# Re-placing the small SBUF scratch tensors around the loop, outer and tail regions of a decoder kernel

A Trainium2 kernel in raw Bass, reviewed for correctness before it was run.

## The reference

~~~python
import numpy as np
import jax
import jax.numpy as jnp
def _softmax(x, axis=-1):
    return jax.nn.softmax(x, axis=axis)
def _gelu(x):
    return jax.nn.gelu(x, approximate=True)
def _silu(x):
    return jax.nn.silu(x)
def _sigmoid(x):
    return jax.nn.sigmoid(x)
def _layernorm(x, axis=-1, eps=1e-05):
    m = jnp.mean(x, axis=axis, keepdims=True)
    v = jnp.var(x, axis=axis, keepdims=True)
    return (x - m) / jnp.sqrt(v + eps)
def _scatter_add(tgt, idx, src, axis=0):
    return tgt.at[idx].add(src)
def _segment_sum(src, seg, n):
    return jax.ops.segment_sum(src, seg, n)
kernel_name = 'mk_decoder_preln_d1_seqx_r8_41138e'
def setup_inputs(seed: int=0):
    np.random.seed(seed)
    _w = jnp.asarray
    def _rec_inputs():
        import jax
        import jax.numpy as jnp
        _rk = jax.random.key(seed)
        x = -0.0003929 + 0.9999 * jax.random.normal(jax.random.fold_in(_rk, 1), (32, 64, 512), jnp.float32)
        _lenS = 64 - jax.random.randint(jax.random.fold_in(_rk, 7), (32,), 0, max(1, 64 // 4) + 1, jnp.int32)
        _lenS2 = 64 - jax.random.randint(jax.random.fold_in(_rk, 8), (32,), 0, max(1, 64 // 4) + 1, jnp.int32)
        _ctx_1024P = jax.random.normal(jax.random.fold_in(_rk, 11), (32, 16, 128), jnp.float32)
        _ctx_1024c = jax.random.dirichlet(jax.random.fold_in(_rk, 511), 0.3 * jnp.ones((16,), jnp.float32), (32, 64))
        _ctx_1024t = jnp.einsum('bsk,bkd->bsd', _ctx_1024c, _ctx_1024P)
        _ctx_1024t = _ctx_1024t * jax.lax.rsqrt(jnp.mean(jnp.square(_ctx_1024t)) + 1e-12) * 0.953939
        ctx_1024 = -1.39393e-06 + 0.999914 * (_ctx_1024t + 0.3 * jax.random.normal(jax.random.fold_in(_rk, 611), (32, 64, 128), jnp.float32))
        _validS = jnp.arange(64)[None, :] < _lenS[:, None]
        _validS2 = jnp.arange(64)[None, :] < _lenS2[:, None]
        _causal = jnp.tril(jnp.ones((64, 64), dtype=bool))
        mask_SxS2_ff0 = jnp.where(jnp.ones((64, 64), dtype=bool), 0.0, -1000000000.0).astype(jnp.float32)
        return (x, ctx_1024, mask_SxS2_ff0)
    x, ctx_1024, mask_SxS2_ff0 = _rec_inputs()
    def _L0_attn_setup():
        import jax, jax.numpy as jnp
        import numpy as np
        B_, L_, HID = (1, 256, 512)
        H, P, N, G, K, CS = (128, 64, 128, 8, 4, 32)
        INTER = H * P
        CONV = INTER + 2 * G * N
        PROJ = INTER + CONV + H
        GS = INTER // G
        EPS = 1e-05
        def _ssd(x, A, Bm, Cm, Dp, dt, dt_bias):
            b, l = x.shape[:2]
            nc = l // CS
            dt = jax.nn.softplus(dt + dt_bias)
            dt = jnp.clip(dt, 0.0, None)
            dA = dt * A
            rep = H // G
            Bh = jnp.repeat(Bm, rep, axis=2)
            Ch = jnp.repeat(Cm, rep, axis=2)
            xc = x.reshape(b, nc, CS, H, P)
            Bc = Bh.reshape(b, nc, CS, H, N)
            Cc = Ch.reshape(b, nc, CS, H, N)
            dtc = dt.reshape(b, nc, CS, H)
            cum = jnp.cumsum(dA.reshape(b, nc, CS, H), axis=2)
            Ldec = jnp.exp(cum[:, :, :, None, :] - cum[:, :, None, :, :])
            mask = jnp.tril(jnp.ones((CS, CS), bool))
            Ldec = jnp.where(mask[None, None, :, :, None], Ldec, 0.0)
            scores = jnp.einsum('bcihn,bcjhn->bcijh', Cc, Bc) * Ldec * dtc[:, :, None, :, :]
            y_intra = jnp.einsum('bcijh,bcjhp->bcihp', scores, xc)
            dlast = jnp.exp(cum[:, :, -1:, :] - cum)
            states = jnp.einsum('bcjh,bcjhn,bcjhp->bchpn', dtc * dlast, Bc, xc)
            cdec = jnp.exp(cum[:, :, -1, :])
            def step(s, inp):
                st, dc = inp
                return (dc[:, :, None, None] * s + st, s)
            s0 = jnp.zeros((b, H, P, N), x.dtype)
            _, prev = jax.lax.scan(step, s0, (jnp.moveaxis(states, 1, 0), jnp.moveaxis(cdec, 1, 0)))
            prev = jnp.moveaxis(prev, 0, 1)
            y_inter = jnp.einsum('bcihn,bchpn->bcihp', Cc * jnp.exp(cum)[..., None], prev)
            y = (y_intra + y_inter).reshape(b, l, H, P) + Dp[None, None, :, None] * x
            return y
        key = jax.random.key(seed)
        ks = jax.random.split(key, 5)
        s = 0.02
        return {'input_states': jax.random.normal(ks[0], (B_, L_, HID), jnp.float32), 'in_proj_w': jax.random.normal(ks[1], (PROJ, HID), jnp.float32) * s, 'conv_w': jax.random.normal(ks[2], (CONV, 1, K), jnp.float32) * 0.2, 'conv_b': jnp.zeros((CONV,), jnp.float32), 'dt_bias': jnp.ones((H,), jnp.float32), 'A_log': jnp.log(jnp.arange(1, H + 1, dtype=jnp.float32)), 'D': jnp.ones((H,), jnp.float32), 'norm_w': jnp.ones((INTER,), jnp.float32), 'out_w': jax.random.normal(ks[3], (HID, INTER), jnp.float32) * s}
    _L0_attn_all = _L0_attn_setup()
    _L0_attn_in = {k: v for k, v in _L0_attn_all.items() if k in ('in_proj_w', 'conv_w', 'conv_b', 'dt_bias', 'A_log', 'D', 'norm_w', 'out_w')}
    del _L0_attn_all
    def _L0_xattn_setup():
        import math
        import jax, jax.numpy as jnp
        import numpy as np
        N_HEADS = 32
        N_KV_HEADS = 8
        N_REP = N_HEADS // N_KV_HEADS
        HEAD_DIM = 512 // N_HEADS
        key = jax.random.key(seed)
        kq, kk, kv = jax.random.split(key, 3)
        B, S, T = (2, 256, 256)
        q = jax.random.normal(kq, (B, S, N_HEADS * HEAD_DIM), dtype=jnp.float32)
        k = jax.random.normal(kk, (B, T, N_KV_HEADS * HEAD_DIM), dtype=jnp.float32)
        v = jax.random.normal(kv, (B, T, N_KV_HEADS * HEAD_DIM), dtype=jnp.float32)
        mask = jnp.zeros((S, T), dtype=jnp.float32)
        return {'q': q, 'k': k, 'v': v, 'start_pos': 0, 'mask': mask}
    _L0_xattn_all = _L0_xattn_setup()
    _L0_xattn_in = {k: v for k, v in _L0_xattn_all.items() if k in ()}
    del _L0_xattn_all
    def _L0_ffn_setup():
        import jax, jax.numpy as jnp
        import numpy as np
        LORA_R = 16
        SCALE = 16.0 / np.sqrt(16.0)
        NUM_EXPERTS = 4
        TOP_K = 2
        IN_F = 512
        OUT_F = 512
        key = jax.random.key(seed)
        k_x, k_a, k_b, k_r = jax.random.split(key, 4)
        x = jax.random.normal(k_x, (2, 256, IN_F), dtype=jnp.float32)
        A = jax.random.normal(k_a, (NUM_EXPERTS, LORA_R, IN_F), dtype=jnp.float32) * (1.0 / np.sqrt(IN_F))
        B = jax.random.normal(k_b, (NUM_EXPERTS, OUT_F, LORA_R), dtype=jnp.float32) * 0.02
        Wr = jax.random.normal(k_r, (NUM_EXPERTS, IN_F), dtype=jnp.float32) * 0.02
        return {'x': x, 'A': A, 'B': B, 'Wr': Wr}
    _L0_ffn_all = _L0_ffn_setup()
    _L0_ffn_in = {k: v for k, v in _L0_ffn_all.items() if k in ('A', 'B', 'Wr')}
    del _L0_ffn_all
    return {'x': x, 'ctx_1024': ctx_1024, 'mask_SxS2_ff0': mask_SxS2_ff0, 'L0_attn_in_proj_w': _L0_attn_in['in_proj_w'], 'L0_attn_conv_w': _L0_attn_in['conv_w'], 'L0_attn_conv_b': _L0_attn_in['conv_b'], 'L0_attn_dt_bias': _L0_attn_in['dt_bias'], 'L0_attn_A_log': _L0_attn_in['A_log'], 'L0_attn_D': _L0_attn_in['D'], 'L0_attn_norm_w': _L0_attn_in['norm_w'], 'L0_attn_out_w': _L0_attn_in['out_w'], 'L0_ffn_A': _L0_ffn_in['A'], 'L0_ffn_B': _L0_ffn_in['B'], 'L0_ffn_Wr': _L0_ffn_in['Wr']}
def reference(x, ctx_1024, mask_SxS2_ff0, L0_attn_in_proj_w, L0_attn_conv_w, L0_attn_conv_b, L0_attn_dt_bias, L0_attn_A_log, L0_attn_D, L0_attn_norm_w, L0_attn_out_w, L0_ffn_A, L0_ffn_B, L0_ffn_Wr):
    import jax
    import jax.numpy as jnp
    def _L0_attn_ref(input_states, in_proj_w, conv_w, conv_b, dt_bias, A_log, D, norm_w, out_w):
        import jax, jax.numpy as jnp
        import numpy as np
        B_, L_, HID = (1, 256, 512)
        H, P, N, G, K, CS = (128, 64, 128, 8, 4, 32)
        INTER = H * P
        CONV = INTER + 2 * G * N
        PROJ = INTER + CONV + H
        GS = INTER // G
        EPS = 1e-05
        def _ssd(x, A, Bm, Cm, Dp, dt, dt_bias):
            b, l = x.shape[:2]
            nc = l // CS
            dt = jax.nn.softplus(dt + dt_bias)
            dt = jnp.clip(dt, 0.0, None)
            dA = dt * A
            rep = H // G
            Bh = jnp.repeat(Bm, rep, axis=2)
            Ch = jnp.repeat(Cm, rep, axis=2)
            xc = x.reshape(b, nc, CS, H, P)
            Bc = Bh.reshape(b, nc, CS, H, N)
            Cc = Ch.reshape(b, nc, CS, H, N)
            dtc = dt.reshape(b, nc, CS, H)
            cum = jnp.cumsum(dA.reshape(b, nc, CS, H), axis=2)
            Ldec = jnp.exp(cum[:, :, :, None, :] - cum[:, :, None, :, :])
            mask = jnp.tril(jnp.ones((CS, CS), bool))
            Ldec = jnp.where(mask[None, None, :, :, None], Ldec, 0.0)
            scores = jnp.einsum('bcihn,bcjhn->bcijh', Cc, Bc) * Ldec * dtc[:, :, None, :, :]
            y_intra = jnp.einsum('bcijh,bcjhp->bcihp', scores, xc)
            dlast = jnp.exp(cum[:, :, -1:, :] - cum)
            states = jnp.einsum('bcjh,bcjhn,bcjhp->bchpn', dtc * dlast, Bc, xc)
            cdec = jnp.exp(cum[:, :, -1, :])
            def step(s, inp):
                st, dc = inp
                return (dc[:, :, None, None] * s + st, s)
            s0 = jnp.zeros((b, H, P, N), x.dtype)
            _, prev = jax.lax.scan(step, s0, (jnp.moveaxis(states, 1, 0), jnp.moveaxis(cdec, 1, 0)))
            prev = jnp.moveaxis(prev, 0, 1)
            y_inter = jnp.einsum('bcihn,bchpn->bcihp', Cc * jnp.exp(cum)[..., None], prev)
            y = (y_intra + y_inter).reshape(b, l, H, P) + Dp[None, None, :, None] * x
            return y
        b, l, _ = input_states.shape
        proj = input_states @ in_proj_w.T
        gate = proj[..., :INTER]
        xBC = proj[..., INTER:INTER + CONV]
        dt = proj[..., INTER + CONV:]
        xin = jnp.moveaxis(xBC, 1, 2)
        conv = jax.lax.conv_general_dilated(xin, conv_w, (1,), [(K - 1, 0)], dimension_numbers=('NCH', 'OIH', 'NCH'), feature_group_count=CONV)
        xBC = jax.nn.silu(jnp.moveaxis(conv, 1, 2) + conv_b)
        hs = xBC[..., :INTER].reshape(b, l, H, P)
        Bm = xBC[..., INTER:INTER + G * N].reshape(b, l, G, N)
        Cm = xBC[..., INTER + G * N:].reshape(b, l, G, N)
        A = -jnp.exp(A_log)
        y = _ssd(hs, A, Bm, Cm, D, dt, dt_bias).reshape(b, l, INTER)
        g = y * jax.nn.silu(gate)
        gg = g.reshape(b, l, G, GS)
        var = jnp.mean(gg * gg, axis=-1, keepdims=True)
        g = (gg * jax.lax.rsqrt(var + EPS)).reshape(b, l, INTER) * norm_w
        return g @ out_w.T
    def _L0_xattn_ref(q, k, v, start_pos, mask):
        import math
        import jax, jax.numpy as jnp
        import numpy as np
        N_HEADS = 32
        N_KV_HEADS = 8
        N_REP = N_HEADS // N_KV_HEADS
        HEAD_DIM = 512 // N_HEADS
        b, s, _ = q.shape
        t = k.shape[1]
        xq = q.reshape(b, s, N_KV_HEADS, N_REP, HEAD_DIM)
        xk = k.reshape(b, t, N_KV_HEADS, HEAD_DIM)
        xv = v.reshape(b, t, N_KV_HEADS, HEAD_DIM)
        scores = jnp.einsum('bsgrd,btgd->bgrst', xq, xk) / math.sqrt(HEAD_DIM)
        scores = scores + mask
        probs = jax.nn.softmax(scores.astype(jnp.float32), axis=-1).astype(q.dtype)
        out = jnp.einsum('bgrst,btgd->bsgrd', probs, xv)
        return out.reshape(b, s, N_HEADS * HEAD_DIM)
    def _L0_ffn_ref(x, A, B, Wr):
        import jax, jax.numpy as jnp
        import numpy as np
        LORA_R = 16
        SCALE = 16.0 / np.sqrt(16.0)
        NUM_EXPERTS = 4
        TOP_K = 2
        IN_F = 512
        OUT_F = 512
        orig_shape = x.shape
        flat = x.reshape(-1, orig_shape[-1])
        logits = flat @ Wr.T
        topk_vals, topk_idx = jax.lax.top_k(logits, TOP_K)
        T = flat.shape[0]
        neg_inf = jnp.finfo(logits.dtype).min
        sparse = jnp.full_like(logits, neg_inf)
        rows = jnp.arange(T)[:, None]
        sparse = sparse.at[rows, topk_idx].set(topk_vals)
        gates = jax.nn.softmax(sparse, axis=-1)
        mid = jnp.einsum('tf,erf->ter', flat, A)
        all_deltas = jnp.einsum('ter,eor->teo', mid, B) * SCALE
        delta = jnp.sum(gates[:, :, None] * all_deltas, axis=1)
        return delta.reshape(*orig_shape[:-1], -1)
    x = x + _L0_attn_ref(_layernorm(x, axis=-1), L0_attn_in_proj_w, L0_attn_conv_w, L0_attn_conv_b, L0_attn_dt_bias, L0_attn_A_log, L0_attn_D, L0_attn_norm_w, L0_attn_out_w)
    x = x + _L0_xattn_ref(_layernorm(x, axis=-1), ctx_1024, ctx_1024, 0, mask_SxS2_ff0)
    x = x + _L0_ffn_ref(_layernorm(x, axis=-1), L0_ffn_A, L0_ffn_B, L0_ffn_Wr)
    return x
_drawn_inputs = setup_inputs
def setup_inputs(seed=0):
    import zlib
    import numpy as np
    out = dict(_drawn_inputs(seed))
    spreads = {'mask_SxS2_ff0': (0.0, 0.8),
     'L0_attn_conv_b': (0.0, 0.1),
     'L0_attn_dt_bias': (1.0, 0.6),
     'L0_attn_D': (1.0, 0.2),
     'L0_attn_norm_w': (1.0, 0.2)}
    factors = {'L0_attn_A_log': 8.0}
    for name, (base, spread) in spreads.items():
        noise = np.random.default_rng([zlib.crc32(name.encode()), seed]).standard_normal(out[name].shape)
        drawn = base * np.exp(spread * noise) if base else spread * noise
        out[name] = jnp.asarray(drawn.astype(out[name].dtype))
    for name, factor in factors.items():
        out[name] = (out[name] * factor).astype(out[name].dtype)
    return out
~~~

## The kernel before

This version passed the check below.

Parts that the change does not touch are left out, as marked.

~~~python
import numpy as np
import concourse.bass as bass
from concourse import mybir
from collections import namedtuple
from contextlib import ExitStack
P = 128
NSEQ, SEQ, HID = 32, 64, 512
TOKENS = NSEQ * SEQ
KT = HID // P
HEADS, HDIM, NSTATE, GROUPS, TAPS = 128, 64, 128, 8, 4
INTER = HEADS * HDIM
HPG = HEADS // GROUPS
CPG = INTER // GROUPS // P
TB = 512
NTB = TOKENS // TB
SPB = TB // SEQ
QT = TB // P
ITERS = NTB * GROUPS
UNITS = 2 + 2 * CPG
CONVS = 2 + CPG
PARAMS = 5 * CONVS + CPG
KV, REP, HD = 8, 4, 16
EXPERTS, RANK = 4, 16
LORA_SCALE = 16.0 / 16.0 ** 0.5
MIDW = EXPERTS * RANK
NTILE = TOKENS // P
ORDER = ["B", "C"] + [f"{kind}{c}" for c in range(CPG) for kind in "XG"]
CONV_ORDER = [u for u in ORDER if u[0] != "G"]
RAW_W, RAW_O = 5, 2
RING_W, RING_O = 6, 4
GATES = 3
SUMS = CPG - 1
def decoder_kernel(nc, x, ctxv, amask, wt, wdt, owt, params, dtb, alog, ffa, ffb,
                   ident, c_mask, c_bd, c_v2, c_eq, out):
    F32, F32R = mybir.dt.float32, mybir.dt.float32r
    ACT, ALU, AX = mybir.ActivationFunctionType, mybir.AluOpType, mybir.AxisListType
    CUM = nc.dram_tensor("cum_scr", [NTB, 2, HEADS, QT, SEQ], F32, kind="Internal").ap()
    WS = nc.dram_tensor("ws_scr", [GROUPS, UNITS, P, 2 * KT * P], F32, kind="Internal").ap()
    OWS = nc.dram_tensor("ows_scr", [GROUPS, CPG, P, 2 * HID], F32, kind="Internal").ap()
    outer = ExitStack()
    with outer:
        def alloc(stack):
            def sb(name, shape, dt=F32, align=None):
                wide = 4 * int(np.prod(shape[1:])) >= 256
                return stack.enter_context(nc.sbuf_tensor(name, shape, dt, align_bytes=align or (64 if wide else 32)))
            return sb
        def sem(name):
            return outer.enter_context(nc.semaphore(name))
        sb = alloc(outer)
        id_sb = sb("id_sb", [P, P])
        half_neg = sb("half_neg", [P, QT])
        ones = sb("ones", [P, 1])
        am = sb("am", [P, SEQ])
        bd = sb("bd", [P, KV // 2])
        v2m = sb("v2m", [P, P])
        eq = sb("eq", [P, EXPERTS * EXPERTS])
        wa = sb("wa", [P, KT, MIDW + EXPERTS])
        cmask = sb("cmask", [P, SEQ])
        cpar = sb("cpar", [P, 5 * CONVS])
        dpar = sb("dpar", [P, CPG])
        dts = sb("dts", [P, QT, HPG])
        msv = sb("msv", [P, QT])
        rms = sb("rms", [P, QT])
        st6 = sb("st6", [P, QT, 6])
        mv = sb("mv", [P, QT, 2])
        ve = sb("ve", [P, QT])
        rstd = sb("rstd", [P, QT])
        spare = sb("spare", [P, 1])
        dtbs = sb("dtbs", [P, 1])
        als = sb("als", [P, 1])
        nega = sb("nega", [P, 3])
        acb = sb("acb", [P, 2, QT, HID], align=2048)
        wb = sb("wb", [MIDW, HID])
        p_in = [outer.enter_context(nc.psum_tensor(f"p_in{b}", [P, 512], F32)) for b in range(2)]
        p_y = outer.enter_context(nc.psum_tensor("p_y", [P, 2, 512], F32))
        p_out = [outer.enter_context(nc.psum_tensor(f"p_out{b}", [P, 512], F32)) for b in range(QT)]
        main = ExitStack()
        sb = alloc(main)
        w_ring = sb("w_ring", [P, RING_W, 2, KT, P], F32R, align=2048)
        loop = ExitStack()
        sb = alloc(loop)
        xnb = [sb(f"xnb{b}", [P, 2, KT, TB], F32R, align=2048) for b in range(2)]
        dtk = sb("dtk", [P, 2, QT, HEADS])
        cumk = sb("cumk", [P, 2, QT, HEADS])
        decay = sb("decay", [P, 2, 8, QT, SEQ])
        b_t = sb("b_t", [P, TB])
        c_t = sb("c_t", [P, TB])
        cv = sb("cv", [P, 2, TB])
        x_t = sb("x_t", [P, 2, TB])
        x_tok = sb("x_tok", [P, 2, QT, P])
        sg = sb("sg", [P, GATES, TB])
        t_y = sb("t_y", [P, 2, TB])
        g_f = sb("g_f", [P, 2, TB])
        o_ring = sb("o_ring", [P, RING_O, 2, HID], F32R, align=2048)
        g_hi = sb("g_hi", [P, 2, TB], F32R, align=2048)
        g_lo = sb("g_lo", [P, 2, TB], F32R, align=2048)
        g_sq = sb("g_sq", [P, 2, TB])
        ss = sb("ss", [P, TB])
        cbt = sb("cbt", [P, QT, SEQ])
        par_all = sb("par_all", [P, GROUPS, PARAMS])
        xt = sb("xt", [P, HID])
        wd = sb("wd", [P, 2, KT, P], F32R)
        dtraw = sb("dtraw", [P, TB])
        d_e = sb("d_e", [P, TB])
        d_s = sb("d_s", [P, TB])
        cum = sb("cum", [P, TB])
        VW = 2 * HD + 2
        TILE_WIDE = (("sc", [2, 2, 2 * KV // 2, SEQ]), ("row", [HID]), ("col", [KT, P]), ("x2s", [HID]))
        TILE_REST = (("p_t", [REP, KV // 2, P]), ("ctx", [P]), ("ctx_t", [P]), ("v2r", [2, P]), ("v2", [2, KV // 2, VW]), ("kbd", [2, KV // 2, SEQ]),
                     ("mid", [MIDW + EXPERTS]), ("midg", [MIDW]), ("m_t", [P]), ("mx", [REP * KV]), ("sm", [REP * KV]), ("rs", [REP * KV]),
                     ("st", [6]), ("mv", [2]), ("ve", [1]), ("rd", [1]), ("nm", [1]), ("nb", [1]), ("pw", [EXPERTS * EXPERTS]), ("pe", [EXPERTS * EXPERTS]),
                     ("rank", [EXPERTS]), ("lmax", [1]), ("gates", [EXPERTS]), ("gsum", [1]))
        Tile = namedtuple("Tile", [name for name, _ in TILE_WIDE + TILE_REST])
        def tile_part(sb, part, tag):
            return {name: sb(f"{name}_{tag}", [MIDW if name == "m_t" else P] + shape) for name, shape in part}
        rest = tile_part(sb, TILE_REST, "l")
        raw = ExitStack()
        sb = alloc(raw)
        raw_w = sb("raw_w", [P, RAW_W, KT * P])
        raw_o = sb("raw_o", [P, RAW_O, HID + 1])
        raw.close()
        wide = ExitStack()
        loop_tile = Tile(**tile_part(alloc(wide), TILE_WIDE, "l"), **rest)
        wide.close()
        loop.close()
        main.close()
        tail = ExitStack()
        sb = alloc(tail)
        tail_tiles = [Tile(**tile_part(sb, TILE_WIDE, q), **tile_part(sb, TILE_REST, q)) for q in range(QT)]
        tail.close()
        const_in = sem("const_in"); const_cp = sem("const_cp"); par_in = sem("par_in")
        x0_in = [sem(f"x0_in{q}") for q in range(QT)]; xt_in = sem("xt_in")
        var_done = sem("var_done"); rstd_done = sem("rstd_done"); xn_done = sem("xn_done")
        xtr_done = sem("xtr_done"); xh_done = sem("xh_done"); xl_done = sem("xl_done")
        dtp_done = sem("dtp_done"); dtr_done = sem("dtr_done")
        wd_in = sem("wd_in"); wdh_done = sem("wdh_done"); wdl_done = sem("wdl_done")
        e_done = sem("e_done"); dtf_done = sem("dtf_done"); dtt_done = sem("dtt_done"); dtk_done = sem("dtk_done")
        cumt_done = sem("cumt_done"); cum_done = sem("cum_done"); cum_st = sem("cum_st")
        raww_in = [sem(f"raww_in{s}") for s in range(RAW_W)]; whi_done = sem("whi_done"); wlo_done = sem("wlo_done")
        rawo_in = [sem(f"rawo_in{s}") for s in range(RAW_O)]; ohi_done = sem("ohi_done"); olo_done = sem("olo_done")
        w_st = [sem(f"w_st{s}") for s in range(RING_W)]; w_ld = [sem(f"w_ld{s}") for s in range(RING_W)]
        o_st = [sem(f"o_st{s}") for s in range(RING_O)]; o_ld = [sem(f"o_ld{s}") for s in range(RING_O)]
        e_in = [sem("e_in0"), sem("e_in1")]; acc_in = [sem("acc_in0"), sem("acc_in1")]
        acc_done = sem("acc_done")
        par_done = sem("par_done"); dpar_done = sem("dpar_done")
        in_done = sem("in_done"); tap0_done = sem("tap0_done"); conv_done = sem("conv_done")
        silu_done = sem("silu_done"); gate_done = sem("gate_done")
        dif_done = sem("dif_done"); clamp_done = sem("clamp_done"); exp_done = sem("exp_done"); cb_done = sem("cb_done"); cbt_done = sem("cbt_done")
        s_done = sem("s_done"); tr_done = sem("tr_done"); xtok_done = sem("xtok_done")
        y_done = sem("y_done"); yread = sem("yread"); g_done = sem("g_done")
        sq_done = sem("sq_done"); ghi_done = sem("ghi_done"); glo_done = sem("glo_done"); ss_done = sem("ss_done")
        out_done = sem("out_done"); ms_done = sem("ms_done"); msv_done = sem("msv_done"); rms_done = sem("rms_done")
        dve_own = sem("dve_own"); act_own = sem("act_own"); tap_own = sem("tap_own"); ln_own = sem("ln_own")
        dif_first = sem("dif_first"); clamp_first = sem("clamp_first"); exp_first = sem("exp_first"); s_first = sem("s_first")
        first_in = [sem(f"first_in{h}") for h in range(2)]
        nega_done = sem("nega_done"); cst_done = sem("cst_done"); hold = sem("hold"); dts_done = sem("dts_done")
        post_const = sem("post_const"); tile_in = sem("tile_in"); tail_in = [sem(f"tail_in{q}") for q in range(QT)]
        var1_done = sem("var1_done"); rstd1_done = sem("rstd1_done"); rd_done = [sem("rd_done0"), sem("rd_done1")]; var2_done = sem("var2_done"); rstd2_done = sem("rstd2_done"); x2_done = sem("x2_done")
        qn_done = sem("qn_done"); qt_done = sem("qt_done"); qtc_done = sem("qtc_done"); ct_done = sem("ct_done"); ctc_done = sem("ctc_done")
        v2_done = sem("v2_done"); v1_done = sem("v1_done"); kbd_done = sem("kbd_done"); part_done = sem("part_done"); sum_done = sem("sum_done")
        qk_done = [sem(f"qk_done{h}") for h in range(2)]; sc_done = [sem(f"sc_done{h}") for h in range(2)]; sc_copied = [sem(f"sc_copied{h}") for h in range(2)]
        mx_done = [sem(f"mx_done{h}") for h in range(2)]; sub_done = [sem(f"sub_done{h}") for h in range(2)]
        pexp_done = [sem(f"pexp_done{h}") for h in range(2)]; pt_done = [sem(f"pt_done{h}") for h in range(2)]
        ptc_done = [sem(f"ptc_done{h}") for h in range(2)]
        pv_done = sem("pv_done"); at_read = sem("at_read");
        fn_done = sem("fn_done"); ft_done = sem("ft_done"); ftc_done = sem("ftc_done"); midp_done = sem("midp_done"); mid_done = sem("mid_done")
        gsub_done = sem("gsub_done"); gexp_done = sem("gexp_done"); mg_done = sem("mg_done"); mt_done = sem("mt_done"); mtc_done = sem("mtc_done")
        dl_done = sem("dl_done"); yo_done = sem("yo_done"); out_st = sem("out_st")
        def number(tb, g):
            return tb * GROUPS + g
        def first(n):
            return isinstance(n, int) and n == 0
        def final(n):
            return isinstance(n, int) and n == ITERS - 1
        def iterations(eng, body):
            for tb in range(NTB):
                for g in range(GROUPS):
                    body(tb, g)
        def coming(tb, g):
            return QT * (tb + 1) + g if tb + 1 < NTB and g < QT else None
        def is_at(tb, g, at):
            return tb + 1 < NTB and g == at
        def opening(tb, g):
            return QT * (tb - 1) + g // 2 if tb >= 1 and g % 2 == 0 else None
        def closing(tb, g):
            return QT * (tb - 1) + g // 2 if tb >= 1 and g % 2 == 1 else None
        def former(t):
            return t - 1 if t is not None and t >= 1 else None
        FIRST_SPLITS = 5
        LOOP_TILES = QT * (NTB - 1)
        TAIL_PE = {2: (2, 4, 8, 13), 3: (3, 7, 10, 16), 5: (6, 12, 14, 21), 7: (11, 17, 19, 24), 8: (15, 20, 22, 27), 9: (18, 23, 25, 29), 12: (26, 30, 31, 35), 13: (28, 32, 33, 37), 15: (34, 36, 39, 42), 16: (38, 40, 41, 43), 17: (0,), 18: (5,), 19: (9,), 20: (1,)}
        TAIL_ACT = {2: (3, 7, 12, 16), 4: (13, 17, 19, 25), 6: (15, 21, 23, 29), 7: (14, 20, 22, 28), 8: (18, 24, 26, 31), 12: (30, 36, 37, 44), 13: (32, 38, 39, 46), 14: (33, 40, 43, 47), 15: (42, 45, 48, 49), 17: (0,), 18: (2,), 19: (9,), 20: (8,), 21: (1, 4, 6, 11), 22: (27, 34, 35, 41), 23: (5,), 24: (10,)}
        TAIL_DVE = {0: (0, 1, 3, 5), 3: (None, 7, 11, 17), 4: (6, 9, 12, 18), 5: (None, 13, 15, 20), 6: (8, 14, 16, 22), 10: (19, 23, 25, 29), 11: (21, 24, 26, 30), 14: (27, 31, 32, 35), 15: (28, 33, 34, 36), 16: (37, 38, 39, 40), 17: (2,), 18: (4,), 19: (10,)}
        TAIL_POOL = {0: (2, 3, 5, 7), 1: (1, 4, 6, 9), 4: (8, 11, 12, 15), 6: (10, 13, 14, 17), 11: (16, 18, 19, 20), 17: (0,)}
        TAIL_BANKS = ((p_in[0][:, :], p_in[1][:, :]), (p_out[0][:, :], p_out[1][:, :]),
                      (p_out[2][:, :], p_out[3][:, :]), (p_y[:, 0, :], p_y[:, 1, :]))
        def waves(stage, places):
            turns = [(at, q, k) for k, ats in places.items() for q, at in enumerate(ats) if at is not None]
            for _, q, k in sorted(turns):
                y0, y1 = TAIL_BANKS[q]
                stage(k, q, LOOP_TILES + q, tail_tiles[q], y0, y1)
        def ahead(g, v):
            return (g, v) if v < UNITS else (g + 1, v - UNITS)
        def units_of(step):
            return (RING_W, RING_W + 1) if step < 0 else (RING_W + 2 + 2 * step, RING_W + 3 + 2 * step)
        def outs_of(step):
            return {2: (), 3: (2, 3)}.get(step, (step,) if step >= 0 else ())
        def in_bank(k, n):
            return p_out[k - 2][:, :] if first(n) and 2 <= k < 6 else p_in[k % 2][:, :]
        def quad(half):
            return slice(4 * half, 4 * half + 4)
        first_tiles = (t_y[:, 0, :], t_y[:, 1, :], g_f[:, 0, :], xt[:, :])
        block = outer.enter_context(nc.Block())
        @block.sync
        def _(sp):
# ... lines 216 to 220 left out
            sp.dma_start(id_sb[:, :], ident).then_inc(const_in, 16)
            for dst, src in ((dtbs[:, :], dtb), (als[:, :], alog), (cmask[:, :], c_mask)):
                sp.dma_start(dst, src).then_inc(const_in, 16)
            def raw_weights(g, k):
# ... lines 225 to 231 left out
            def store_out(g, c):
                sp.dma_start(OWS[g, c], o_ring[:, c % RING_O, :, :].rearrange("p a d -> p (a d)").bitcast(F32)) \
                    .then_inc(o_st[c % RING_O], 16)
            def load_weights(g, k):
                sp.dma_start(w_ring[:, k % RING_W, :, :, :].rearrange("p a k c -> p (a k c)").bitcast(F32), WS[g, k]) \
                    .then_inc(w_ld[k % RING_W], 16)
            def load_out(g, c):
                sp.dma_start(o_ring[:, c % RING_O, :, :].rearrange("p a d -> p (a d)").bitcast(F32), OWS[g, c]) \
                    .then_inc(o_ld[c % RING_O], 16)
            def split_unit(g, k):
                sp.wait_ge(wlo_done, UNITS * g + k + 1)
# ... lines 243 to 258 left out
            sp.dma_start(par_all[:, :, :], params).then_inc(par_in, 16)
            sp.dma_start(acb[:, 1, :, :], x[TB:2 * TB, :].rearrange("(h p) d -> p h d", p=P)).then_inc(acc_in[1], 16)
            for k in range(RING_W):
                split_unit(0, k)
# ... lines 263 to 265 left out
            def load_context(t, S, signal):
                sp.dma_start(S.ctx[:, :], ctxv[t * P:(t + 1) * P, :]).then_inc(signal, 16)
                for h in range(2):
                    sp.dma_start(S.v2r[h * SEQ:(h + 1) * SEQ, :, :], ctxv[t * P:(t + 1) * P, :].rearrange("(s t) d -> t s d", s=2)) \
                        .then_inc(signal, 16)
            def store_tile(t, S):
                sp.wait_ge(yo_done, t + 1)
                sp.dma_start(out[t * P:(t + 1) * P, :], S.x2s[:, :]).then_inc(out_st, 16)
            def store_cum(b):
                sp.wait_ge(cum_done, b + 1)
# ... lines 276 to 283 left out
            def following(tb, g):
                return (tb + 1, 0) if isinstance(g, int) and g == GROUPS - 1 else (tb, g + 1)
            def body(tb, g):
                n = number(tb, g)
# ... lines 288 to 290 left out
                if first_g and tb == 1:
                    for s in range(RING_W):
                        sp.wait_ge(w_st[s], 16 * (GROUPS * UNITS // RING_W))
                    for s in range(RING_O):
                        sp.wait_ge(o_st[s], 16 * (GROUPS * CPG // RING_O))
                if not first(n):
                    sp.wait_ge(y_done, CPG * n)
                    load_decay(tb, g, 1)
                def refill_outs(step):
                    for w in outs_of(step):
# ... lines 301 to 304 left out
                        elif not (gone and tb == NTB - 1):
                            sp.wait_ge(out_done, CPG * n + w - RING_O + 1)
                            if tb == 0:
                                sp.wait_ge(o_st[c % RING_O], 16 * (GROUPS * CPG // RING_O))
                            load_out(go % GROUPS if isinstance(go, int) else go, c)
                for step in range(-1, CPG):
# ... lines 311 to 315 left out
                    if step == 1 and first_g and tb >= 2:
                        sp.wait_ge(x2_done, QT * (tb - 1))
                        sp.dma_start(acb[:, tb % 2, :, :], x[tb * TB:(tb + 1) * TB, :].rearrange("(h p) d -> p h d", p=P)) \
                            .then_inc(acc_in[tb % 2], 16)
                    if step == 5 and tb + 1 < NTB and g < QT - 1:
# ... lines 321 to 371 left out
            for q in range(QT):
                if q == 3:
                    sp.wait_ge(ms_done, ITERS)
                    sp.wait_ge(glo_done, CPG * ITERS)
                load_context(LOOP_TILES + q, tail_tiles[q], tail_in[q])
            store_tile(LOOP_TILES - 1, loop_tile)
            for q in range(QT):
                store_tile(LOOP_TILES + q, tail_tiles[q])
            sp.wait_ge(out_st, 16 * NTILE)
        @block.tensor
        def _(pe):
            def mm(o, l, r, first, last):
                return nc.tensor.matmul(o, lhsT=l, rhs=r, start=first, stop=last)
            def normal_tile(tile, src, bank):
                pe.wait_ge(xn_done, tile + 1)
                for k in range(KT):
                    ins = nc.tensor.transpose(bank[:, k * P:(k + 1) * P], src[:, k * P:(k + 1) * P], id_sb[:, :])
                ins.then_inc(xtr_done, 1)
            def step_sizes(b):
                j = 0
                for w, a in ((0, 0), (1, 0), (0, 1)):
                    if a == 1:
                        pe.wait_ge(xl_done, QT * (b + 1))
                    elif w == 0:
                        pe.wait_ge(xh_done, QT * (b + 1))
                    for kt in range(KT):
                        ins = mm(p_y[:, 1, :], wd[:, w, kt, :], xnb[b % 2][:, a, kt, :], j == 0, j == 3 * KT - 1)
                        j += 1
                ins.then_inc(dtp_done, 1)
# ... lines 401 to 412 left out
            def unit(k, tb, g, n, between=None):
# ... lines 414 to 435 left out
                for w, a in ((0, 0), (0, 1), (1, 0)):
                    if a == 1 and between is not None:
                        to_tokens(between, n)
                    for kt in range(KT):
                        ins = mm(in_bank(k, n), w_ring[:, k % RING_W, w, kt, :], xnb[tb % 2][:, a, kt, :], j == 0, j == 3 * KT - 1)
                        j += 1
# ... lines 442 to 486 left out
            def slot(k, tb, g, n):
                t, u = opening(tb, g), closing(tb, g)
                y0, y1 = p_y[:, 0, :], p_y[:, 1, :]
                S = loop_tile
# ... lines 491 to 524 left out
            def context_in(t, S, y1):
                nc.tensor.transpose(y1[:, 0:P], S.ctx[:, :], id_sb[:, :]).then_inc(ct_done, 1)
            def rows_in(t, S, y0):
                pe.wait_ge(qn_done, t + 1)
# ... lines 529 to 615 left out
            def gated(t, S, y0):
                pe.wait_ge(mg_done, t + 1)
                nc.tensor.transpose(y0[0:MIDW, 0:P], S.midg[:, :], id_sb[:, :]).then_inc(mt_done, 1)
            def delta(t, S, y0):
                pe.wait_ge(mtc_done, t + 1)
                mm(y0, S.m_t[:, :], wb[:, :], True, True).then_inc(dl_done, 1)
            def heads(c, tb, g, n):
                if first(n) and c == 0:
# ... lines 624 to 643 left out
            def project(c, tb, n, tiles=range(QT)):
                if tiles[0] == 0:
                    if tb == 0:
                        pe.wait_ge(olo_done, CPG * n + c + 1)
                    else:
                        pe.wait_ge(o_ld[c % RING_O], 16 * ((CPG // RING_O) * (n - GROUPS) + c // RING_O + 1))
                    pe.wait_ge(glo_done, CPG * n + c + 1)
                    if c == 0 and not first(n):
# ... lines 652 to 732 left out
            c = CPG - 1
            pe.wait_ge(o_ld[c % RING_O], 16 * ((CPG // RING_O) * (ITERS - 1 - GROUPS) + c // RING_O + 1))
            pe.wait_ge(glo_done, CPG * ITERS)
            for h in range(QT):
# ... lines 737 to 744 left out
            KEPT_BUSY = {(2, 0): 4, (3, 0): 3, (12, 3): 6}
# ... lines 746 to 789 left out
        def _(act):
            def copy(dst, src, func=ACT.Copy, **kw):
                return nc.scalar.activation(dst, src, func, **kw)
            def high(tile, dst, bank):
                act.wait_ge(xtr_done, tile + 1)
                copy(dst, bank.rearrange("p (k t) -> p k t", k=KT)).then_inc(xh_done, 1)
            def raw_steps(b):
                act.wait_ge(dtp_done, b + 1)
                copy(d_s[:, :], p_y[:, 1, :], ACT.Abs, bias=dtbs[:, :]).then_inc(act_own, 1)
                if b == 0:
                    exp_steps(b)
                copy(dtraw[:, :], p_y[:, 1, :], ACT.Relu, bias=dtbs[:, :]).then_inc(dtr_done, 1)
            def exp_steps(b):
                act.wait_ge(act_own, b + 1)
# ... lines 804 to 820 left out
            def split_o(g, c, busy=None):
                act.wait_ge(rawo_in[c % RAW_O], 16 * ((CPG // RAW_O) * g + c // RAW_O + 1))
                if busy is not None:
                    act.wait_ge(out_done, busy)
                    act.wait_ge(o_st[c % RING_O], 16 * ((CPG // RING_O) * g + c // RING_O))
                raw = raw_o[:, c % RAW_O, :]
                copy(o_ring[:, c % RING_O, 0, :], raw[:, 0:HID], scale=raw[:, HID:HID + 1]).then_inc(ohi_done, 1)
            act.wait_ge(const_in, 16 * 4)
            copy(nega[:, 0:1], als[:, :], ACT.Exp).then_inc(nega_done, 1)
            for k in range(FIRST_SPLITS):
                split_w(0, k)
# ... lines 832 to 872 left out
            def g_high(c, n):
                act.wait_ge(g_done, CPG * n + c + 1)
                if c >= 2 or not first(n):
                    act.wait_ge(out_done, CPG * n + c - 1)
                copy(g_hi[:, c % 2, :], g_f[:, c % 2, :]).then_inc(ghi_done, 1)
            def square(c, n):
                act.wait_ge(g_done, CPG * n + c + 1)
# ... lines 880 to 981 left out
            def slot(k, tb, g):
                t, u = opening(tb, g), closing(tb, g)
                y0, y1 = p_y[:, 0, :], p_y[:, 1, :]
                S = loop_tile
# ... lines 986 to 1010 left out
            def context_out(t, S, y1):
                act.wait_ge(ct_done, t + 1)
                copy(S.ctx_t[:, :], y1[:, 0:P]).then_inc(ctc_done, 1)
            def rows_out(t, S, y0):
                act.wait_ge(qt_done, t + 1)
                copy(S.col[:, :, :].rearrange("p r t -> p (r t)"), y0).then_inc(qtc_done, 1)
            def scores_out(t, S, half, banks):
                act.wait_ge(qk_done[half], t + 1)
# ... lines 1019 to 1030 left out
            def features(t, S, y0):
                act.wait_ge(ft_done, t + 1)
                copy(S.col[:, :, :].rearrange("p k t -> p (k t)"), y0).then_inc(ftc_done, 1)
            def middle(t, S, y0):
                act.wait_ge(midp_done, t + 1)
                copy(S.mid[:, :], y0[:, 0:MIDW + EXPERTS]).then_inc(mid_done, 1)
            def gate_exp(t, S):
                act.wait_ge(gsub_done, t + 1)
                copy(S.gates[:, :], S.gates[:, :], ACT.Exp).then_inc(gexp_done, 1)
            def middle_by_rank(t, S, y0):
                act.wait_ge(mt_done, t + 1)
                copy(S.m_t[:, :], y0[0:MIDW, 0:P]).then_inc(mtc_done, 1)
            iterations(act, body)
            def ones_out(S):
# ... lines 1045 to 1057 left out
            def normalised(t, S, dst, src, ready, done):
                act.wait_ge(ready, t + 1)
                copy(dst, src, ACT.Identity, bias=S.nb[:, :], scale=S.rd[:, :]).then_inc(done, 1)
            def stage(k, q, t, S, y0, y1):
                if k == 21:
# ... lines 1063 to 1093 left out
        def _(dve):
            V = nc.vector
# ... lines 1096 to 1107 left out
            def aggregate(q, seen):
                dve.wait_ge(ln_own, seen)
                dve.sem_inc(hold, 1)
                V.bn_aggr(mv[:, q, :], st6[:, q, :]).then_inc(ln_own, 1)
            def moments(tile, src):
                dve.wait_ge(xn_done, tile)
                V.bn_stats(st6[:, 0, :], src).then_inc(ln_own, 1)
                aggregate(0, 2 * tile + 1)
                dve.wait_ge(ln_own, 2 * tile + 2)
                V.tensor_scalar(ve[:, 0:1], mv[:, 0, 1:2], 1e-5, None, ALU.add).then_inc(var_done, 1)
            def normal(tile, dst, src, free):
                if free is not None:
                    dve.wait_ge(xtr_done, free)
                dve.wait_ge(rstd_done, max(tile + 1, QT))
                q = tile if tile < QT else 0
                V.tensor_scalar(dst, src, mv[:, q, 0:1], rstd[:, q:q + 1], ALU.subtract, ALU.mult).then_inc(xn_done, 1)
            def low(tile, dst, hi, bank):
                dve.wait_ge(xh_done, tile + 1)
                V.tensor_tensor(dst, bank.rearrange("p (k t) -> p k t", k=KT), hi.bitcast(F32), ALU.subtract).then_inc(xl_done, 1)
            def lows(q):
                tok = slice(q * P, (q + 1) * P)
                low(q, xnb[0][:, 1, :, tok], xnb[0][:, 0, :, tok], p_out[q][:, :])
            for q in range(QT):
                dve.wait_ge(x0_in[q], 16)
                V.bn_stats(st6[:, q, :], acb[:, 0, q, :]).then_inc(ln_own, 1)
                if q >= 1:
                    aggregate(q - 1, 2 * q)
            aggregate(QT - 1, 2 * QT - 1)
            dve.wait_ge(ln_own, 2 * QT)
            V.tensor_scalar(ve[:, :], mv[:, :, 1], 1e-5, None, ALU.add).then_inc(var_done, QT)
            for q in range(QT):
                normal(q, first_tiles[q], acb[:, 0, q, :], None)
# ... lines 1140 to 1144 left out
            def o_low(g, c):
                dve.wait_ge(ohi_done, CPG * g + c + 1)
                raw = raw_o[:, c % RAW_O, :]
                V.scalar_tensor_tensor(o_ring[:, c % RING_O, 1, :], raw[:, 0:HID], raw[:, HID:HID + 1],
                                       o_ring[:, c % RING_O, 0, :].bitcast(F32), ALU.mult, ALU.subtract).then_inc(olo_done, 1)
            def softplus(b, parts):
                half = (slice(0, TB // 2), slice(TB // 2, TB))
# ... lines 1152 to 1187 left out
            def skips(g, n):
                V.tensor_copy(dpar[:, :], par_all[:, bass.ds(g, 1), 5 * CONVS:PARAMS].rearrange("p a k -> p (a k)")).then_inc(dpar_done, 1)
            def steps(tb, g):
                V.tensor_copy(dts[:, :, :], dtk[:, tb % 2, :, bass.ds(g * HPG, HPG)]).then_inc(dts_done, 1)
# ... lines 1192 to 1245 left out
            def variance(n):
                dve.wait_ge(ms_done, n + 1)
                V.tensor_scalar(msv[:, :], p_y[:, 1, 0:QT], 1.0 / (CPG * P), 1e-5, ALU.mult, ALU.add).then_inc(msv_done, 1)
            def accumulate(tb, n):
                if tb >= 1:
# ... lines 1251 to 1259 left out
            def early(k, tb, g):
                t, u, tile = opening(tb, g), closing(tb, g), coming(tb, g)
                S = loop_tile
# ... lines 1263 to 1276 left out
            def late(k, tb, g):
                t, u, tile = opening(tb, g), closing(tb, g), coming(tb, g)
                y0, y1 = p_y[:, 0, :], p_y[:, 1, :]
                S = loop_tile
# ... lines 1281 to 1319 left out
            def query(t, S, src):
                dve.wait_ge(rstd1_done, t + 1)
                V.tensor_scalar(S.row[:, :].rearrange("p (r g d) -> p r g d", g=KV, r=REP), src.rearrange("p (g r d) -> p r g d", g=KV, r=REP),
                                S.mv[:, 0:1], S.rd[:, :], ALU.subtract, ALU.mult).then_inc(qn_done, 1)
            def scored(t, S, half, banks):
                dve.wait_ge(qk_done[half], t + 1)
# ... lines 1326 to 1365 left out
            def residual(t, S, x1):
                dve.wait_ge(at_read, t + 1)
                if 1 <= t < LOOP_TILES:
                    dve.wait_ge(out_st, 16 * t)
                V.tensor_tensor(S.x2s[:, :], S.row[:, :], x1, ALU.add).then_inc(x2_done, 1)
                dve.wait_ge(x2_done, t + 1)
                moments_of(S, S.x2s[:, :]).then_inc(var2_done, 1)
            def expert_row(t, S):
                dve.wait_ge(rstd2_done, t + 1)
                V.tensor_scalar(S.row[:, :], S.x2s[:, :], S.mv[:, 0:1], S.rd[:, :], ALU.subtract, ALU.mult).then_inc(fn_done, 1)
            def logits(t, S):
                dve.wait_ge(mid_done, t + 1)
                lg = S.mid[:, MIDW:MIDW + EXPERTS]
                link(V.tensor_reduce(S.lmax[:, :], lg, AX.X, ALU.max))
                V.tensor_scalar(S.gates[:, :], lg, S.lmax[:, :], None, ALU.subtract).then_inc(gsub_done, 1)
            def experts(t, S):
                lg = S.mid[:, MIDW:MIDW + EXPERTS]
# ... lines 1383 to 1396 left out
                V.scalar_tensor_tensor(S.midg[:, :].rearrange("p (e r) -> p e r", e=EXPERTS),
                                       S.mid[:, 0:MIDW].rearrange("p (e r) -> p e r", e=EXPERTS), S.gsum[:, :],
                                       S.gates[:, :].unsqueeze(2).broadcast_to([P, EXPERTS, RANK]), ALU.mult, ALU.mult).then_inc(mg_done, 1)
            def result(t, S, y0):
                dve.wait_ge(dl_done, t + 1)
                V.scalar_tensor_tensor(S.x2s[:, :], y0, LORA_SCALE, S.x2s[:, :], ALU.mult, ALU.add).then_inc(yo_done, 1)
            def body(tb, g):
                n = number(tb, g)
# ... lines 1405 to 1502 left out
            def accumulate_tile(q):
# ... lines 1504 to 1507 left out
                x1 = acb[:, (NTB - 1) % 2, q, :]
                V.scalar_tensor_tensor(x1, p_out[q][:, :], rms[:, q:q + 1], x1, ALU.mult, ALU.add).then_inc(sum_done, 1)
            def stage(k, q, t, S, y0, y1):
                x1 = acb[:, (NTB - 1) % 2, q, :]
# ... lines 1512 to 1519 left out
                if k == 10:
                    attended_totals(t, S, (y0, y1))
                    dve.wait_ge(at_read, t + 1)
                    V.tensor_tensor(S.x2s[:, :], S.row[:, :], x1, ALU.add).then_inc(x2_done, 1)
                if k == 11:
                    dve.wait_ge(x2_done, t + 1)
                    moments_and_mean(S, S.x2s[:, :]).then_inc(var2_done, 1)
                if k == 14:
                    logits(t, S)
# ... lines 1529 to 1540 left out
        def _(pool):
            T = nc.gpsimd.tensor_tensor
            pool.wait_ge(cst_done, 2)
            def deviation(tile):
                pool.wait_ge(var_done, tile + 1)
                T(rstd[:, 0:1], ve[:, 0:1], half_neg[:, 0:1], ALU.pow).then_inc(rstd_done, 1)
            pool.wait_ge(var_done, QT)
            T(rstd[:, :], ve[:, :], half_neg[:, :], ALU.pow).then_inc(rstd_done, QT)
            def w_low(g, k):
                pool.wait_ge(whi_done, UNITS * g + k + 1)
# ... lines 1551 to 1554 left out
            def g_low(c, n):
                pool.wait_ge(ghi_done, CPG * n + c + 1)
                T(g_lo[:, c % 2, :], g_f[:, c % 2, :], g_hi[:, c % 2, :].bitcast(F32), ALU.subtract).then_inc(glo_done, 1)
            def sum_squares(c, n):
                if c == 1:
# ... lines 1560 to 1567 left out
            def inverse_rms(n):
                pool.wait_ge(msv_done, n + 1)
                T(rms[:, :], msv[:, :], half_neg[:, :], ALU.pow).then_inc(rms_done, 1)
            def deviation_of(t, S, var, done):
                pool.wait_ge(var, t + 1)
                T(S.rd[:, :], S.ve[:, :], half_neg[:, 0:1], ALU.pow).then_inc(done, 1)
            def keys_values(t, S):
                pool.wait_ge(ctc_done, t + 1)
                if t == 0:
                    pool.wait_ge(post_const, 16 * 7)
                T(S.kbd[:, :, :, :], S.ctx_t[:, :].rearrange("p (s t) -> p s t", s=2).unsqueeze(2).broadcast_to([P, 2, KV // 2, SEQ]),
                  bd[:, :].unsqueeze(1).unsqueeze(3).broadcast_to([P, 2, KV // 2, SEQ]), ALU.mult).then_inc(kbd_done, 1)
                T(S.v2[:, :, :, 0:2 * HD], S.v2r[:, :, :].rearrange("p s (g c) -> p s g c", g=KV // 2),
                  v2m[:, :].rearrange("p (g c) -> p g c", g=KV // 2).unsqueeze(1).broadcast_to([P, 2, KV // 2, 2 * HD]), ALU.mult).then_inc(v2_done, 1)
            def shifted(t, S, half):
                pool.wait_ge(mx_done[half], t + 1)
                v, part = S.sc[:, half, :, :, :].rearrange("p j g t -> p (j g) t"), REP * KV // 2
                T(v, v, S.mx[:, half * part:(half + 1) * part].unsqueeze(2).broadcast_to([P, part, SEQ]), ALU.subtract).then_inc(sub_done[half], 1)
            def differences_half(half):
                pool.wait_ge(first_in[half], 32)
# ... lines 1588 to 1601 left out
            def body(tb, g):
# ... lines 1603 to 1617 left out
                S = loop_tile
# ... lines 1619 to 1666 left out
            def deviation_and_shift(q, t, S, part, var, done):
                pool.wait_ge(var, t + 1)
                T(S.rd[:, :], S.ve[:, :], half_neg[:, 0:1], ALU.pow).then_inc(rd_done[part], 1)
                pool.wait_ge(rd_done[part], q + 1)
                T(S.nb[:, :], S.nm[:, :], S.rd[:, :], ALU.mult).then_inc(done, 1)
            def stage(k, q, t, S, y0, y1):
                if k == 17:
# ... lines 1674 to 1686 left out
def kernel(**inputs):
# ... lines 1688 to 1735 left out
    aps = {n: nc.dram_tensor(n, v.shape, mybir.dt.from_np(v.dtype), kind="ExternalInput").ap() for n, v in arrays.items()}
    aps["out"] = nc.dram_tensor("out", (TOKENS, HID), mybir.dt.float32, kind="ExternalOutput").ap()
# ... lines 1738 to 1741 left out
~~~

## The change

The change repacks SBUF without touching any instruction. The attention and expert scratch `mx`, `sm`, `rs`, `pw` and `pe` of the loop tile move into the padding in front of `acb`. The layer-norm, RMS and step-size scalars, which the loop uses, move out of the outer region and sit beside `xnb` and `o_ring`. The 2048-byte alignment of `xnb`, `o_ring`, `g_hi` and `g_lo` is dropped so the small tensors can sit between the large ones, and the loop peak gets slightly smaller.

~~~diff
--- before.py
+++ after.py
@@ -56,20 +56,21 @@
         eq = sb("eq", [P, EXPERTS * EXPERTS])
         wa = sb("wa", [P, KT, MIDW + EXPERTS])
         cmask = sb("cmask", [P, SEQ])
         cpar = sb("cpar", [P, 5 * CONVS])
-        dpar = sb("dpar", [P, CPG])
         dts = sb("dts", [P, QT, HPG])
-        msv = sb("msv", [P, QT])
-        rms = sb("rms", [P, QT])
-        st6 = sb("st6", [P, QT, 6])
-        mv = sb("mv", [P, QT, 2])
-        ve = sb("ve", [P, QT])
-        rstd = sb("rstd", [P, QT])
-        spare = sb("spare", [P, 1])
-        dtbs = sb("dtbs", [P, 1])
-        als = sb("als", [P, 1])
         nega = sb("nega", [P, 3])
+        VW = 2 * HD + 2
+        TILE_WIDE = (("sc", [2, 2, 2 * KV // 2, SEQ]), ("row", [HID]), ("col", [KT, P]), ("x2s", [HID]))
+        TILE_REST = (("p_t", [REP, KV // 2, P]), ("ctx", [P]), ("ctx_t", [P]), ("v2r", [2, P]), ("v2", [2, KV // 2, VW]), ("kbd", [2, KV // 2, SEQ]),
+                     ("mid", [MIDW + EXPERTS]), ("midg", [MIDW]), ("m_t", [P]),
+                     ("st", [6]), ("mv", [2]), ("ve", [1]), ("rd", [1]), ("nm", [1]), ("nb", [1]),
+                     ("rank", [EXPERTS]), ("lmax", [1]), ("gates", [EXPERTS]), ("gsum", [1]))
+        TILE_SMALL = (("mx", [REP * KV]), ("sm", [REP * KV]), ("rs", [REP * KV]), ("pw", [EXPERTS * EXPERTS]), ("pe", [EXPERTS * EXPERTS]))
+        Tile = namedtuple("Tile", [name for name, _ in TILE_WIDE + TILE_REST + TILE_SMALL])
+        def tile_part(sb, part, tag):
+            return {name: sb(f"{name}_{tag}", [MIDW if name == "m_t" else P] + shape) for name, shape in part}
+        loop_small = tile_part(sb, TILE_SMALL, "l")
         acb = sb("acb", [P, 2, QT, HID], align=2048)
         wb = sb("wb", [MIDW, HID])
         p_in = [outer.enter_context(nc.psum_tensor(f"p_in{b}", [P, 512], F32)) for b in range(2)]
         p_y = outer.enter_context(nc.psum_tensor("p_y", [P, 2, 512], F32))
@@ -78,9 +79,17 @@
         sb = alloc(main)
         w_ring = sb("w_ring", [P, RING_W, 2, KT, P], F32R, align=2048)
         loop = ExitStack()
         sb = alloc(loop)
-        xnb = [sb(f"xnb{b}", [P, 2, KT, TB], F32R, align=2048) for b in range(2)]
+        xnb = []
+        st6 = sb("st6", [P, QT, 6])
+        mv = sb("mv", [P, QT, 2])
+        xnb.append(sb("xnb0", [P, 2, KT, TB], F32R))
+        msv = sb("msv", [P, QT])
+        rms = sb("rms", [P, QT])
+        ve = sb("ve", [P, QT])
+        rstd = sb("rstd", [P, QT])
+        xnb.append(sb("xnb1", [P, 2, KT, TB], F32R))
         dtk = sb("dtk", [P, 2, QT, HEADS])
         cumk = sb("cumk", [P, 2, QT, HEADS])
         decay = sb("decay", [P, 2, 8, QT, SEQ])
         b_t = sb("b_t", [P, TB])
@@ -90,11 +99,15 @@
         x_tok = sb("x_tok", [P, 2, QT, P])
         sg = sb("sg", [P, GATES, TB])
         t_y = sb("t_y", [P, 2, TB])
         g_f = sb("g_f", [P, 2, TB])
-        o_ring = sb("o_ring", [P, RING_O, 2, HID], F32R, align=2048)
-        g_hi = sb("g_hi", [P, 2, TB], F32R, align=2048)
-        g_lo = sb("g_lo", [P, 2, TB], F32R, align=2048)
+        o_ring = sb("o_ring", [P, RING_O, 2, HID], F32R)
+        dpar = sb("dpar", [P, CPG])
+        spare = sb("spare", [P, 1])
+        dtbs = sb("dtbs", [P, 1])
+        als = sb("als", [P, 1])
+        g_hi = sb("g_hi", [P, 2, TB], F32R)
+        g_lo = sb("g_lo", [P, 2, TB], F32R)
         g_sq = sb("g_sq", [P, 2, TB])
         ss = sb("ss", [P, TB])
         cbt = sb("cbt", [P, QT, SEQ])
         par_all = sb("par_all", [P, GROUPS, PARAMS])
@@ -103,18 +116,9 @@
         dtraw = sb("dtraw", [P, TB])
         d_e = sb("d_e", [P, TB])
         d_s = sb("d_s", [P, TB])
         cum = sb("cum", [P, TB])
-        VW = 2 * HD + 2
-        TILE_WIDE = (("sc", [2, 2, 2 * KV // 2, SEQ]), ("row", [HID]), ("col", [KT, P]), ("x2s", [HID]))
-        TILE_REST = (("p_t", [REP, KV // 2, P]), ("ctx", [P]), ("ctx_t", [P]), ("v2r", [2, P]), ("v2", [2, KV // 2, VW]), ("kbd", [2, KV // 2, SEQ]),
-                     ("mid", [MIDW + EXPERTS]), ("midg", [MIDW]), ("m_t", [P]), ("mx", [REP * KV]), ("sm", [REP * KV]), ("rs", [REP * KV]),
-                     ("st", [6]), ("mv", [2]), ("ve", [1]), ("rd", [1]), ("nm", [1]), ("nb", [1]), ("pw", [EXPERTS * EXPERTS]), ("pe", [EXPERTS * EXPERTS]),
-                     ("rank", [EXPERTS]), ("lmax", [1]), ("gates", [EXPERTS]), ("gsum", [1]))
-        Tile = namedtuple("Tile", [name for name, _ in TILE_WIDE + TILE_REST])
-        def tile_part(sb, part, tag):
-            return {name: sb(f"{name}_{tag}", [MIDW if name == "m_t" else P] + shape) for name, shape in part}
-        rest = tile_part(sb, TILE_REST, "l")
+        rest = {**tile_part(sb, TILE_REST, "l"), **loop_small}
         raw = ExitStack()
         sb = alloc(raw)
         raw_w = sb("raw_w", [P, RAW_W, KT * P])
         raw_o = sb("raw_o", [P, RAW_O, HID + 1])
@@ -125,9 +129,9 @@
         loop.close()
         main.close()
         tail = ExitStack()
         sb = alloc(tail)
-        tail_tiles = [Tile(**tile_part(sb, TILE_WIDE, q), **tile_part(sb, TILE_REST, q)) for q in range(QT)]
+        tail_tiles = [Tile(**tile_part(sb, TILE_WIDE, q), **tile_part(sb, TILE_REST + TILE_SMALL, q)) for q in range(QT)]
         tail.close()
         const_in = sem("const_in"); const_cp = sem("const_cp"); par_in = sem("par_in")
         x0_in = [sem(f"x0_in{q}") for q in range(QT)]; xt_in = sem("xt_in")
         var_done = sem("var_done"); rstd_done = sem("rstd_done"); xn_done = sem("xn_done")
~~~

## The check

The check is the build for the chip, then a run in the instruction-level simulator with its race detector on. The run must end, and the outputs must be finite and agree with the reference within bounds. The ways it can end:

A. it passes
B. a data race: two accesses to the same memory (SBUF, PSUM or DRAM) that nothing orders, a PSUM bank conflict among them
C. a semaphore race: a wait that different increments can meet, or an increment or clear that is not ordered with a wait and can change what the wait sees
D. deadlock or hang: instructions wait on each other for ever, whether the build finds the cycle, the simulator stops, or the run times out
E. NaN or inf turns up in an output or on the way
F. wrong values: finite, but they differ from the reference by more than the check allows
G. a read of memory that was never written or still holds another tile's data, or an access out of bounds
H. the build refuses the kernel: no space, an operand or instruction that the hardware rules do not allow, or a check of the builder such as low-precision accumulation
I. the chip stops the program with an error

## The review, before the run

No instruction, wait or increment changes. The risk lies in addresses: `loop.close()` and `main.close()` hand their space to `tail_tiles`, so anything moved into `loop` can now be overwritten in the tail. Addresses below are bytes per partition from the first tensor, assuming a stack allocator.

**Space.** The outer small tensors now end at 3872. `acb` stays at 4096, `wb` ends at 22528 and `w_ring` at 47104. The loop peak with `raw_o` goes from 212744 to 212616, under about 208 KiB. It fits.

**Builder.** `rest` merges `TILE_REST` with `loop_small`, and the tail passes `TILE_REST + TILE_SMALL`. Every `Tile` field is supplied once and names stay unique. `wd` was already F32R without the 2048 alignment, so dropping it elsewhere should be legal.

**Tail map.** Each tail tile is 29632 bytes, as before. They start at 22528, 52160, 81792 and 111424, and end at 141056.

**`dpar`, `spare`, `dtbs`, `als`.** They sit at 151808 to 151908, past the end of the tail. Safe.

**`loop_small`.** It is in `outer`, aliased by nothing. Safe.

**`st6`, `mv`.** They sit at 47104 to 47232, under `tail_tiles[0].v2`. Their last use is `normal` for the tiles prepared in token block 2. `xn_done`, the PE transposes and a whole further block lie between. Safe.

**`ve`, `rstd`.** They are under `tail_tiles[1].col`. Their last use is also in block 2. Safe.

**`msv`.** It is in the same place. Its last read is Pool's `inverse_rms`, ordered by `rms_done` before the accumulation. Safe.

**Shifted large buffers.** `xnb1` through `o_ring` move by 256 bytes. The early tail DMAs (`ctx`, `v2r`) of tiles 1 to 3 still land on the same tensors and slots: `xnb1`, `decay` slot 1 with `b_t`, and `g_f[1]` with `o_ring[0]`. Tile 2's `st` to `nb` now lie over `cv[0]` instead of `cv[1]`, which was consumed long before. Tile 1's `mid` touches the end of `xnb1` but is written late.

**`rms`, the least trusted place.** It sits at 63648 to 63664. `tail_tiles[1].col` spans 62400 to 64448, so it covers all of `rms`. Yet `rms` is live in the tail: `V.scalar_tensor_tensor(x1, p_out[q][:, :], rms[:, q:q + 1], x1, ...)` in `accumulate_tile`. Before the change it was in `outer`, where no tail tile could reach it.

The accumulations appear to be DVE stage 0, at turns `0: (0, 1, 3, 5)`; tile 3 reads `rms[:, 3:4]` at turn 5. `col` is written by ACT's `rows_out`: `copy(S.col..., y0)` behind `qt_done`. Pairing stages 21/2 with the similar 22/12 makes ACT stage 21 the normalised query and stage 2 `rows_out`. Tile 1 then writes `col` at ACT turn 7.

What precedes that write is tile 1's own chain: DVE turn 1, `var1_done`, Pool `rd_done`/`rstd1_done`, ACT turn 4, `qn_done`, PE turn 4, `qt_done`. ACT turn 6 normalises tile 2 and so adds DVE turn 3. The normalisation that depends on tile 3's accumulation is ACT turn 11, after the write.

So the read of `rms[:, 3:4]` at DVE turn 5 and the ACT write at turn 7 seem unordered. If the copy lands first, tile 3 is also scaled by a query value.

One thing that could close this is an omitted wait on `sum_done` for tile 3 in PE or ACT work before ACT turn 7. The visible `rows_out` has only the `qt_done` wait, and tile 1's banks are `p_out[0]` and `p_out[1]`, which need accumulations 0 and 1 only.

**Semaphores and numerics.** Counts are unchanged and no arithmetic differs.

Chances: A 0.35, B 0.52, C 0.01, D 0.01, E 0.01, F 0.05, G 0.02, H 0.02, I 0.01

Forecast: B

## The result

The version failed with a data race.

~~~text
RaceCondition: Single-core race (core 0)
WRITE(col_1) without proper synchronization with prior op READ(rms) which is DVE instruction #3035, but this WRITE is only synchronized with DVE instructions through #3025.
Prior Instruction I-35278 : DVE TensorScalarPtr wait:S[part_done]>=4 out=[dt.float32@acb_set+3584:[[4096, 128], [1, 512]]] in=[dt.float32@p_out3_set:[[512, 128], [1, 512]], dt.float32@rms_set+3:[[4, 128], [1, 1]], dt.float32@acb_set+3584:[[4096, 128], [1, 512]]] op0=AluOpType.mult reverse0=False op1=AluOpType.add reverse1=False apply_transpose=False is_tensor_scalar_addr=False is_scalar_tensor_tensor=True is_tensor_tensor_scan=False negate_second_output=False  update:S[sum_done]++1
Current Instruction I-28515 : ACT Activation wait:S[qt_done]>=14 out=[dt.float32@col_1_set:[[512, 128], [1, 512]]] in=[dt.float32@p_out0_set:[[512, 128], [1, 512]], 0, 1, 0] func=ActivationFunctionType.Copy  update:S[qtc_done]++1
~~~

## The repair

A later version passed the same check. Against the failing version:

~~~diff
--- before.py
+++ after.py
@@ -75,41 +75,41 @@
         p_in = [outer.enter_context(nc.psum_tensor(f"p_in{b}", [P, 512], F32)) for b in range(2)]
         p_y = outer.enter_context(nc.psum_tensor("p_y", [P, 2, 512], F32))
         p_out = [outer.enter_context(nc.psum_tensor(f"p_out{b}", [P, 512], F32)) for b in range(QT)]
         main = ExitStack()
         sb = alloc(main)
         w_ring = sb("w_ring", [P, RING_W, 2, KT, P], F32R, align=2048)
         loop = ExitStack()
         sb = alloc(loop)
         xnb = []
+        ve = sb("ve", [P, QT])
+        rstd = sb("rstd", [P, QT])
+        spare = sb("spare", [P, 1])
+        dtbs = sb("dtbs", [P, 1])
+        xnb.append(sb("xnb0", [P, 2, KT, TB], F32R))
         st6 = sb("st6", [P, QT, 6])
         mv = sb("mv", [P, QT, 2])
-        xnb.append(sb("xnb0", [P, 2, KT, TB], F32R))
-        msv = sb("msv", [P, QT])
-        rms = sb("rms", [P, QT])
-        ve = sb("ve", [P, QT])
-        rstd = sb("rstd", [P, QT])
         xnb.append(sb("xnb1", [P, 2, KT, TB], F32R))
         dtk = sb("dtk", [P, 2, QT, HEADS])
         cumk = sb("cumk", [P, 2, QT, HEADS])
         decay = sb("decay", [P, 2, 8, QT, SEQ])
         b_t = sb("b_t", [P, TB])
         c_t = sb("c_t", [P, TB])
         cv = sb("cv", [P, 2, TB])
         x_t = sb("x_t", [P, 2, TB])
         x_tok = sb("x_tok", [P, 2, QT, P])
         sg = sb("sg", [P, GATES, TB])
         t_y = sb("t_y", [P, 2, TB])
         g_f = sb("g_f", [P, 2, TB])
         o_ring = sb("o_ring", [P, RING_O, 2, HID], F32R)
         dpar = sb("dpar", [P, CPG])
-        spare = sb("spare", [P, 1])
-        dtbs = sb("dtbs", [P, 1])
+        msv = sb("msv", [P, QT])
+        rms = sb("rms", [P, QT])
         als = sb("als", [P, 1])
         g_hi = sb("g_hi", [P, 2, TB], F32R)
         g_lo = sb("g_lo", [P, 2, TB], F32R)
         g_sq = sb("g_sq", [P, 2, TB])
         ss = sb("ss", [P, TB])
         cbt = sb("cbt", [P, QT, SEQ])
         par_all = sb("par_all", [P, GROUPS, PARAMS])
         xt = sb("xt", [P, HID])
         wd = sb("wd", [P, 2, KT, P], F32R)
~~~

## Why

**The fault.** The change takes `rms = sb("rms", [P, QT])` out of the outer allocations and puts it in `loop`, between `xnb0` and `xnb1`. After `loop.close()` and `main.close()`, `tail_tiles` is allocated over that space. But `rms` is still read in the tail, by `accumulate_tile`: `V.scalar_tensor_tensor(x1, p_out[q][:, :], rms[:, q:q + 1], x1, ALU.mult, ALU.add)`.

**Addresses**, in bytes per partition from the first tensor, for a stack allocator:
- `wb` ends at 22528. `w_ring` takes 24576, so the loop region starts at 47104.
- `st6` and `mv` fill the region up to 47232, and `xnb0` ends at 63616. `msv` is at 63616, and `rms` is at 63648 to 63664.
- A tail tile takes 29632, so tile 1 starts at 52160. After `sc` (8192) and `row` (2048), its `col` spans 62400 to 64448.

All of `rms` therefore lies inside `col_1`, at words 312 to 315 of each partition. The tool confirms the overlap by pairing `col_1` with `rms`.

**The two instructions.** The read has output `acb_set+3584`, which is 2048 + 3 × 512, and it reads `rms_set+3`. It is the accumulation for `q` = 3. The write waits for `qt_done` >= 14. `LOOP_TILES` is 12, so 14 is `t + 1` for t = 13, which is tail tile 1. It is `rows_out`: `copy(S.col[:, :, :].rearrange("p r t -> p (r t)"), y0).then_inc(qtc_done, 1)`, reading `p_out0`, the first bank of tile 1.

`rows_out` waits on tile 1's own transpose. According to the tool, everything ACT has waited for by then orders it only after DVE instruction #3025. The read is #3035, ten instructions later. No wait had to order `rows_out` after tile 3's accumulation while `rms` was outside the tail's space.

**The repair.** It moves `msv` and `rms` to just after `dpar`. `dpar` is at 151808, so `msv` lands at 151840 and `rms` at 151872. The four tail tiles end at 141056. No tail tensor can reach `rms` any more, so the conflict is removed at its cause; the check has not merely been quieted. Only the move of `rms` is needed for the reported race.

The other moves are exchanges of equal room:
- `spare` and `dtbs` leave the gap after `dpar`, which `msv` and `rms` now use.
- `ve`, `rstd`, `spare` and `dtbs` take 128 bytes in front of `xnb0`, the room `st6` and `mv` had.
- `st6` and `mv` take the 128 bytes in front of `xnb1`.

By this arithmetic every large tensor keeps its address. `st6` and `mv` now lie under `col_1`, and the moved `ve`, `rstd`, `spare` and `dtbs` lie under tile 0's `v2`. The passing run reports no race there.

A smaller repair would put only the `rms` line back in `outer`, after `loop_small`. That tensor group ends at 3872 and `acb` starts at 4096, so there is room. Not run.

**Not settled.** The evidence does not show which instruction #3025 is, or through which wait ACT reaches it. The tool names one pair, and whether `msv` would also have been reported is not shown. No run shows what values the race would have produced.

## On a chip

It could do harm: the architecture page of the Trainium skill says the engines run independently and that unsynchronised access to the same memory is a real hazard. If ACT's copy landed before DVE's read, the projection added into tail tile 3 (output rows 1920 to 2047) would be scaled by transposed query values in place of its inverse RMS. Whether the timing on a chip would bring that order about is not shown.

## The review in hindsight

The review named the cause, the two instructions and the right letter. What decided it was asking, for each tensor moved into `loop`, whether the tail still uses it: "Yet `rms` is live in the tail" together with the placement of `col` of tile 1 at 62400 to 64448. It then took the order from the turn tables and found that only accumulations up to tile 2 stood before the write, leaving `rms[:, 3:4]` open. The tool names exactly that read and that `rows_out`.

The closing wait it allowed for, on `sum_done` for tile 3, would have had to sit in omitted lines. The run shows that nothing there ordered the pair.

One statement is loose: "tile 3 is also scaled by a query value". The overlay replaces the `rms` value, so the tile's projection would be scaled by query values alone.

## What to carry to other kernels

When a tensor moves from a long-lived allocation scope into one that is closed and reused, list every later read and write of it, including those in a tail after the main loop. For each such tensor still alive, compute the byte range and find which new tensor covers it; then look for waits that order the new writer after every one of those accesses. Waits written when the two tensors were apart need not order them, so an edit that changes no instruction can still create a race. Moving a tensor past the end of the reused area takes it out of that area's reach, as the repair did for `rms`; its new place needs the same check against whatever else uses those bytes.
